# Regrouping of the probability-tile sums behind the softmax denominator, and their double buffer, in the full-attention phase

A Trainium2 kernel in raw Bass, reviewed for correctness before it was run.

## The reference

~~~python
import numpy as np
import jax
import jax.numpy as jnp
def _softmax(x, axis=-1):
    return jax.nn.softmax(x, axis=axis)
def _gelu(x):
    return jax.nn.gelu(x, approximate=True)
def _silu(x):
    return jax.nn.silu(x)
def _sigmoid(x):
    return jax.nn.sigmoid(x)
def _layernorm(x, axis=-1, eps=1e-5):
    m = jnp.mean(x, axis=axis, keepdims=True)
    v = jnp.var(x, axis=axis, keepdims=True)
    return (x - m) / jnp.sqrt(v + eps)
def _scatter_add(tgt, idx, src, axis=0):
    return tgt.at[idx].add(src)
def _segment_sum(src, seg, n):
    return jax.ops.segment_sum(src, seg, n)
kernel_name = 'mk_vit_tower_d1_tok_img256_03ee64'
def setup_inputs(seed: int = 0):
    np.random.seed(seed)
    _w = jnp.asarray
    def _rec_inputs():
        import jax
        import jax.numpy as jnp
        _rk = jax.random.key(seed)
        x = (-0.000209053 + 0.999977 * jax.random.normal(jax.random.fold_in(_rk, 1), (4, 256, 56, 56), jnp.float32))
        return x
    x = _rec_inputs()
    def _L0_tok_setup():
        import jax, jax.numpy as jnp
        import numpy as np
        B, EMB, HT, WD = (32, 256, 56, 56)
        NH, WS, SHIFTED = (8, 4, True)
        def _rel_indices(ws):
            coords = np.array([[i, j] for i in range(ws) for j in range(ws)])
            rel = coords[None, :, :] - coords[:, None, :] + ws - 1
            return jnp.asarray(rel)
        def _shift_masks(ws):
            m = np.zeros((ws * ws, ws * ws), np.float32)
            s = ws * (ws // 2)
            m[-s:, :-s] = -np.inf
            m[:-s, -s:] = -np.inf
            col = m.reshape(ws, ws, ws, ws).transpose(1, 0, 3, 2).reshape(ws * ws, ws * ws)
            return (jnp.asarray(m), jnp.asarray(col))
        key = jax.random.key(seed)
        ks = jax.random.split(key, 6)
        x = jax.random.normal(ks[0], (B, EMB, HT, WD), jnp.float32)
        s = 1.0 / np.sqrt(EMB)
        w1 = jax.random.uniform(ks[1], (3 * EMB, EMB), jnp.float32, -s, s)
        b1 = jax.random.uniform(ks[2], (3 * EMB,), jnp.float32, -s, s)
        w2 = jax.random.uniform(ks[3], (EMB, EMB), jnp.float32, -s, s)
        b2 = jax.random.uniform(ks[4], (EMB,), jnp.float32, -s, s)
        pos_emb = jax.random.normal(ks[5], (2 * WS - 1, 2 * WS - 1), jnp.float32)
        return {'x': x, 'w1': w1, 'b1': b1, 'w2': w2, 'b2': b2, 'pos_emb': pos_emb}
    _L0_tok_all = _L0_tok_setup()
    _L0_tok_in = {k: v for k, v in _L0_tok_all.items() if k in ('w1', 'b1', 'w2', 'b2', 'pos_emb', )}
    del _L0_tok_all
    def _L0_attn_setup():
        import jax, jax.numpy as jnp
        import numpy as np
        B, N, C, H = (4096, 64, 256, 8)
        key = jax.random.key(seed)
        ks = jax.random.split(key, 6)
        return {'x': jax.random.normal(ks[0], (B, N, C), dtype=jnp.float32), 'qkv_w': jax.random.normal(ks[1], (C, 3 * C), dtype=jnp.float32) * 0.02, 'qkv_b': jax.random.normal(ks[2], (3 * C,), dtype=jnp.float32) * 0.02, 'proj_w': jax.random.normal(ks[3], (C, C), dtype=jnp.float32) * 0.02, 'proj_b': jax.random.normal(ks[4], (C,), dtype=jnp.float32) * 0.02, 'rpb_table': jax.random.normal(ks[5], (2 * N - 1, H), dtype=jnp.float32) * 0.02}
    _L0_attn_all = _L0_attn_setup()
    _L0_attn_in = {k: v for k, v in _L0_attn_all.items() if k in ('qkv_w', 'qkv_b', 'proj_w', 'proj_b', 'rpb_table', )}
    del _L0_attn_all
    def _L0_ffn_setup():
        import jax, jax.numpy as jnp
        import numpy as np
        B, S, D = (8, 4096, 256)
        H = 4 * D
        CAPACITY = 0.5
        key = jax.random.key(seed)
        ks = jax.random.split(key, 6)
        x = jax.random.normal(ks[0], (B, S, D), dtype=jnp.float32)
        attention_mask = jnp.zeros((B, 1, 1, S), dtype=jnp.float32)
        wr = jax.random.normal(ks[1], (D, 1), dtype=jnp.float32) * 0.02
        br = jnp.zeros((1,), dtype=jnp.float32)
        w1 = jax.random.normal(ks[2], (D, H), dtype=jnp.float32) * 0.02
        b1 = jnp.zeros((H,), dtype=jnp.float32)
        w2 = jax.random.normal(ks[3], (H, D), dtype=jnp.float32) * 0.02
        b2 = jnp.zeros((D,), dtype=jnp.float32)
        return {'x': x, 'attention_mask': attention_mask, 'wr': wr, 'br': br, 'w1': w1, 'b1': b1, 'w2': w2, 'b2': b2}
    _L0_ffn_all = _L0_ffn_setup()
    _L0_ffn_in = {k: v for k, v in _L0_ffn_all.items() if k in ('attention_mask', 'wr', 'br', 'w1', 'b1', 'w2', 'b2', )}
    del _L0_ffn_all
    return {
        "x": x,
        "L0_tok_w1": _L0_tok_in["w1"],
        "L0_tok_b1": _L0_tok_in["b1"],
        "L0_tok_w2": _L0_tok_in["w2"],
        "L0_tok_b2": _L0_tok_in["b2"],
        "L0_tok_pos_emb": _L0_tok_in["pos_emb"],
        "L0_attn_qkv_w": _L0_attn_in["qkv_w"],
        "L0_attn_qkv_b": _L0_attn_in["qkv_b"],
        "L0_attn_proj_w": _L0_attn_in["proj_w"],
        "L0_attn_proj_b": _L0_attn_in["proj_b"],
        "L0_attn_rpb_table": _L0_attn_in["rpb_table"],
        "L0_ffn_attention_mask": _L0_ffn_in["attention_mask"],
        "L0_ffn_wr": _L0_ffn_in["wr"],
        "L0_ffn_br": _L0_ffn_in["br"],
        "L0_ffn_w1": _L0_ffn_in["w1"],
        "L0_ffn_b1": _L0_ffn_in["b1"],
        "L0_ffn_w2": _L0_ffn_in["w2"],
        "L0_ffn_b2": _L0_ffn_in["b2"],
    }
def reference(x, L0_tok_w1, L0_tok_b1, L0_tok_w2, L0_tok_b2, L0_tok_pos_emb, L0_attn_qkv_w, L0_attn_qkv_b, L0_attn_proj_w, L0_attn_proj_b, L0_attn_rpb_table, L0_ffn_attention_mask, L0_ffn_wr, L0_ffn_br, L0_ffn_w1, L0_ffn_b1, L0_ffn_w2, L0_ffn_b2):
    import jax
    import jax.numpy as jnp
    def _L0_tok_ref(x, w1, b1, w2, b2, pos_emb):
        import jax, jax.numpy as jnp
        import numpy as np
        B, EMB, HT, WD = (32, 256, 56, 56)
        NH, WS, SHIFTED = (8, 4, True)
        def _rel_indices(ws):
            coords = np.array([[i, j] for i in range(ws) for j in range(ws)])
            rel = coords[None, :, :] - coords[:, None, :] + ws - 1
            return jnp.asarray(rel)
        def _shift_masks(ws):
            m = np.zeros((ws * ws, ws * ws), np.float32)
            s = ws * (ws // 2)
            m[-s:, :-s] = -np.inf
            m[:-s, -s:] = -np.inf
            col = m.reshape(ws, ws, ws, ws).transpose(1, 0, 3, 2).reshape(ws * ws, ws * ws)
            return (jnp.asarray(m), jnp.asarray(col))
        b, c, ht, wd = x.shape
        ws, nh = (WS, NH)
        e = c // nh
        xt = x.reshape(b, c, ht * wd).transpose(0, 2, 1)
        qkv = xt @ w1.T + b1
        qkv = qkv.reshape(b, ht, wd, c, 3)
        if SHIFTED:
            qkv = jnp.roll(qkv, (-ws // 2, -ws // 2), axis=(1, 2))
        Wh, Ww = (ht // ws, wd // ws)
        qkv = qkv.reshape(b, Wh, ws, Ww, ws, e, nh, 3)
        qkv = qkv.transpose(0, 6, 1, 3, 2, 4, 5, 7).reshape(b, nh, Wh, Ww, ws * ws, e, 3)
        Q, K, V = (qkv[..., 0], qkv[..., 1], qkv[..., 2])
        scale = jnp.sqrt(jnp.float32(c / nh))
        wei = jnp.einsum('bhijpe,bhijqe->bhijpq', Q, K) / scale
        rel = _rel_indices(ws)
        wei = wei + pos_emb[rel[..., 0], rel[..., 1]]
        if SHIFTED:
            row_mask, col_mask = _shift_masks(ws)
            wei = wei.at[:, :, -1, :].add(row_mask)
            wei = wei.at[:, :, :, -1].add(col_mask)
        attn = jax.nn.softmax(wei, axis=-1)
        out = jnp.einsum('bhijpq,bhijqe->bhijpe', attn, V)
        out = out.reshape(b, nh, Wh, Ww, ws, ws, e)
        out = out.transpose(0, 2, 4, 3, 5, 1, 6).reshape(b, ht, wd, nh * e)
        out = out.reshape(b, ht * wd, c)
        return out @ w2.T + b2
    def _L0_attn_ref(x, qkv_w, qkv_b, proj_w, proj_b, rpb_table):
        import jax, jax.numpy as jnp
        import numpy as np
        B, N, C, H = (4096, 64, 256, 8)
        Bw, Nw, Cd = x.shape
        nh = rpb_table.shape[1]
        dh = Cd // nh
        scale = dh ** (-0.5)
        qkv = (x @ qkv_w + qkv_b).reshape(Bw, Nw, 3, nh, dh)
        q, k, v = (qkv[:, :, 0], qkv[:, :, 1], qkv[:, :, 2])
        attn = jnp.einsum('bnhd,bmhd->bhnm', q * scale, k)
        coords = jnp.arange(Nw)
        rel_idx = coords[:, None] - coords[None, :] + (Nw - 1)
        bias = jnp.transpose(rpb_table[rel_idx], (2, 0, 1))
        attn = jax.nn.softmax(attn + bias[None], axis=-1)
        out = jnp.einsum('bhnm,bmhd->bnhd', attn, v).reshape(Bw, Nw, Cd)
        return out @ proj_w + proj_b
    def _L0_ffn_ref(x, attention_mask, wr, br, w1, b1, w2, b2):
        import jax, jax.numpy as jnp
        import numpy as np
        B, S, D = (8, 4096, 256)
        H = 4 * D
        CAPACITY = 0.5
        b, s, d = x.shape
        weights = (jnp.einsum('bsd,do->bso', x, wr) + br)[..., 0]
        k = max(1, int(CAPACITY * s))
        kk = k - 1 if k > 1 else 1
        _, idx = jax.lax.top_k(weights, k)
        sel_idx = idx[:, :kk]
        sel = jnp.take_along_axis(x, sel_idx[:, :, None], axis=1)
        h = jax.nn.gelu(jnp.einsum('bkd,dh->bkh', sel, w1) + b1)
        y = jnp.einsum('bkh,hd->bkd', h, w2) + b2
        w_sel = jnp.take_along_axis(weights, sel_idx, axis=1)
        y = y * w_sel[..., None]
        batch_idx = jnp.arange(b)[:, None]
        processed = jnp.zeros_like(x).at[batch_idx, sel_idx].set(y)
        return processed + x
    h = _L0_tok_ref(x, L0_tok_w1, L0_tok_b1, L0_tok_w2, L0_tok_b2, L0_tok_pos_emb)
    h = h + _L0_attn_ref(_layernorm(h, axis=-1), L0_attn_qkv_w, L0_attn_qkv_b, L0_attn_proj_w, L0_attn_proj_b, L0_attn_rpb_table)
    h = h + _L0_ffn_ref(_layernorm(h, axis=-1), L0_ffn_attention_mask, L0_ffn_wr, L0_ffn_br, L0_ffn_w1, L0_ffn_b1, L0_ffn_w2, L0_ffn_b2)
    return h
_drawn_inputs = setup_inputs
def setup_inputs(seed=0):
    import zlib
    import numpy as np
    out = dict(_drawn_inputs(seed))
    spreads = {'L0_ffn_b1': (0.0, 0.8), 'L0_ffn_b2': (0.0, 0.341)}
    factors = {'L0_attn_rpb_table': 200.0}
    for name, (base, spread) in spreads.items():
        noise = np.random.default_rng([zlib.crc32(name.encode()), seed]).standard_normal(out[name].shape)
        drawn = base * np.exp(spread * noise) if base else spread * noise
        out[name] = jnp.asarray(drawn.astype(out[name].dtype))
    for name, factor in factors.items():
        out[name] = (out[name] * factor).astype(out[name].dtype)
    return out
~~~

## The kernel before

This version passed the check below.

Parts that the change does not touch are left out, as marked.

~~~python
from contextlib import ExitStack
import concourse.bass as bass
from concourse import mybir
ALU = mybir.AluOpType
ACT = mybir.ActivationFunctionType
AX = mybir.AxisListType
F32 = mybir.dt.float32
I32 = mybir.dt.int32
U32 = mybir.dt.uint32
F32R = mybir.dt.float32r
B = 4
C = 256
CT = C // 128
SIDE = 56
N = SIDE * SIDE
NH = 8
DH = C // NH
WS = 4
GROUP = SIDE // 2 * WS
UNIT = 2 * GROUP
UNITS = B * N // UNIT
HALFROW = SIDE // 2
CH = 448
CHUNKS = B * N // CH
PER_IMAGE = N // CH
QT = 112
NQ = CH // QT
G = 2
HG = NH // G
FIRST = 64
KT = 1 + (N - FIRST) // 128
SLOTS = 5
STACK = 3 * DH
HID = 4 * C
HT = HID // 128
KEEP = max(1, N // 2) - 1
REL = 127
NEG = -1.0e30
EPS = 1e-5
def view(dram, offset, dims):
    return bass.AP(dram.tensor, offset, dims)
BLK = 128
OWN, MORE = 4, 2
AHEAD = (OWN + MORE) * BLK
ONE = 1
# ... lines 46 to 53 left out
def setup_tables(nc, d):
    with ExitStack() as ctx:
        sb = lambda n, s, t=F32: ctx.enter_context(nc.sbuf_tensor(n, s, t))
        sem = lambda n: ctx.enter_context(nc.semaphore(n))
# ... lines 58 to 131 left out
class FirstPhase:
    def __init__(self, nc, ctx):
        sb = lambda n, s: ctx.enter_context(nc.sbuf_tensor(n, s, F32R))
        sem = lambda n: ctx.enter_context(nc.semaphore(n))
# ... lines 136 to 143 left out
def windows_and_qkv(nc, d, first):
    with ExitStack() as ctx:
        sb = lambda n, s, t=F32: ctx.enter_context(nc.sbuf_tensor(n, s, t))
        ps = lambda n, s: ctx.enter_context(nc.psum_tensor(n, s, F32))
        sems = []
        def sem(name):
            sems.append(ctx.enter_context(nc.semaphore(name)))
            return sems[-1]
        w = sb("w_qkv", [128, CT, 3 * C])
        bias_col = sb("bias_col", [128, 2 * CT])
# ... lines 154 to 161 left out
        logit = [sb(f"logit{i}", [GROUP, NH, GROUP]) for i in range(2)]
        prob = [sb(f"prob{i}", [GROUP, NH, GROUP]) for i in range(2)]
        probT = [sb(f"probT{i}", [GROUP, NH, GROUP]) for i in range(2)]
        top = [sb(f"top{i}", [GROUP, NH]) for i in range(2)]
# ... lines 166 to 207 left out
        SCALE = 1.0 / float(DH) ** 0.5
        QK = 2 * CT
        ROUNDS = UNITS // 2
# ... lines 211 to 219 left out
        def _(sp):
# ... lines 221 to 265 left out
            def first_phase(m, job):
                if m == ROUNDS - 1:
# ... lines 268 to 272 left out
                    elif job == 1:
                        first_corner()
                    else:
                        first_keys(job - 2)
                elif m == ROUNDS and job < 2:
# ... lines 278 to 371 left out
        def _(pe):
# ... lines 373 to 402 left out
            def turn(n, half):
# ... lines 404 to 406 left out
                for h in range(NH):
                    mm = nc.tensor.transpose(ps_t[0:GROUP, h // 4, (h % 4) * GROUP:(h % 4 + 1) * GROUP],
                                             prob[half][:, h, :], ident[0:GROUP, 0:GROUP])
                mm.then_inc(t_ready, 1)
            def weigh(n, u, half):
# ... lines 412 to 453 left out
            def one(m, units, norm, project, last=False):
# ... lines 455 to 457 left out
                if units:
                    scores(n, 0, 1)
                    if project:
                        pe.wait_ge(xT_kept, ONE + CT * before + 1)
                    else:
                        pe.wait_ge(v_kept, ONE + n + 1)
                    project_qk(n + 1, 1, 1, 0)
                if norm:
                    if project:
                        pe.wait_ge(xT_kept, ONE + CT * before + 2)
                    else:
                        pe.wait_ge(qk_kept, ONE + QK * (n + 1) + 2)
                    hidden(m - 1, 0, bank[1])
# ... lines 471 to 497 left out
                if project:
                    if not units:
                        if norm:
                            pe.wait_ge(h_kept, ONE + 2 * (m - 1) + 2)
                        else:
                            pe.wait_ge(full_ready, ONE + QK * before + 1)
                    project_2(before, 2, third)
# ... lines 505 to 560 left out
        def _(dve):
            dve.wait_ge(consts_in, ONE + 16 * (9 + 2 * CT))
            def logits(n, u, half):
                k = 2 * n + half
                dve.wait_ge(s_ready, ONE + k + 1)
                if u:
                    dve.wait_ge(odd_in, ONE + 16 * CT * (n + 1))
                table = (tab_odd if u else tab)[:, half, :, :].rearrange("p c k -> p (c k)")
                table = table.unsqueeze(1).broadcast_to([GROUP, 4, CT * GROUP])
                nc.vector.scalar_tensor_tensor(
# ... lines 571 to 679 left out
        def _(act):
            act.wait_ge(consts_in, ONE + 16 * (9 + 2 * CT))
            act.wait_ge(scaled, ONE + 1)
            FIRST_UNIT = 0
# ... lines 684 to 691 left out
            def exps(n, half):
                k = 2 * n + half
                act.wait_ge(shifted, ONE + k + 1)
                nc.scalar.activation(prob[half][:, :, :], logit[half][:, :, :], ACT.Exp).then_inc(prob_ready, 1)
            def keep_t(n, half):
                k = 2 * n + half
# ... lines 698 to 705 left out
            def keep(m, job, bank):
                act.wait_ge(q_ready, ONE + QK * m + job + 1)
                act.wait_ge(lo_ready, ONE + QK * m + job - job % 2)
                nc.scalar.activation(full[job % 2][:, :], bank[:, 0:CH], ACT.Identity, bias=bias_col2[:, job:job + 1],
                                     scale=SCALE if job < CT else 1.0).then_inc(full_ready, 1)
            def norm_rows(m):
                act.wait_ge(off_ready, ONE + m + 1)
# ... lines 713 to 741 left out
                if project:
                    keep(before, 2, third)
                if units and not last:
                    keep_qk(n + 1, 0, 1, 1)
                if project:
                    keep(before, 3, bank[0])
                if units:
                    keep_t(n, 0)
                if norm:
                    norm_rows(m - 1)
                if units:
                    exps(n, 1)
                    keep_sums(n, 0)
                    keep_t(n, 1)
                    if not last:
                        keep_qk(n + 2, 1, 0, 1)
                if norm:
                    keep_xT(m - 1)
                if units:
                    keep_sums(n, 1)
                    if not last:
                        exps(n + 1, 0)
            keep_qk(FIRST_UNIT, 0, 0, 0)
            keep_qk(FIRST_UNIT, 0, 1, 1)
            keep_qk(1, 1, 0, 1)
            exps(0, 0)
            rounds(act, one)
PHASES = B * G
GROUP_BLOCKS = [range(-(-7 * s // 2), -(-7 * (s + 1) // 2)) for s in range(PER_IMAGE)]
TILE_BLOCK = [7 * s // 2 for s in range(PER_IMAGE)]
MAX_EACH = HG * PER_IMAGE
SPILLS = [8, 24, 12, 28, 16, 32, 20]
TURN_AFTER = 3
SUM_TILES = [(1, 2, 3, 4)] + [(t, t + 1, t + 2) for t in range(5, 23, 3)] + [(23, 24)]
def max_entries():
    entries, ends = [], []
    for s, blocks in enumerate(GROUP_BLOCKS):
        entries += [("max", s, r, j, c) for r in blocks[:MORE] for j in range(HG) for c in range(PER_IMAGE)]
        for p in range(2):
            entries += [("max", s, r, j, c) for r in blocks[MORE:] for j in (2 * p, 2 * p + 1) for c in range(PER_IMAGE)]
            entries.append(("turn", s, p))
    for e in [e for e in entries if e[0] == "turn"]:
        at = entries.index(e)
        entries.remove(e)
        entries.insert(min(len(entries), at + TURN_AFTER), e)
    maxes, need = 0, [MAX_EACH * (blocks[-1] + 1) + spill for blocks, spill in zip(GROUP_BLOCKS, SPILLS)]
    need[-1] -= SPILLS[-1]
    for n, e in enumerate(entries):
        maxes += e[0] == "max"
        if maxes == need[len(ends)] and (n + 1 == len(entries) or entries[n + 1][0] == "max"):
            ends.append(n + 1)
    begins = [SPILLS[-1]] + ends[:-1]
    slots = [[(e, 0) for e in range(a, z)] for a, z in zip(begins, ends)]
    slots[-1] += [(e, 1) for e in range(SPILLS[-1])]
    return entries, slots
def full_attention(nc, d, first_phase):
    with ExitStack() as ctx:
        sb = lambda n, s, t=F32: ctx.enter_context(nc.sbuf_tensor(n, s, t))
        ps = lambda n, s: ctx.enter_context(nc.psum_tensor(n, s, F32))
        sems = []
        def sem(name):
            sems.append(ctx.enter_context(nc.semaphore(name)))
            return sems[-1]
        keys = [first_phase.keys, sb("keys1", [STACK + 1, HG, N], F32R)]
        queries = [first_phase.queries, sb("queries1", [STACK + 1, HG, AHEAD], F32R)]
        values = [sb(f"values{u}", [128, KT, HG * DH]) for u in range(2)]
        corner_hi, corner_lo = first_phase.corner_hi, first_phase.corner_lo
        prob = sb("prob3", [128, SLOTS, HG, CH])
        tile_sum = [sb(f"tile_sum{i}", [128, HG, CH]) for i in range(2)]
        ident_r = sb("ident_r", [128, 128], F32R)
        ones = sb("ones3", [128, 2, DH])
# ... lines 813 to 817 left out
        SB = 3
        MB = 3
# ... lines 820 to 835 left out
        HALVES = PER_IMAGE * PHASES
        TILES = HG * KT
        SUMS = len(SUM_TILES)
        D_ITEMS = SUMS + 1
        BEHIND = SLOTS - 1
        RECIPS = 8
        NORMALIZE_AT = 21
        ROUND = G * PER_IMAGE
        entries, slots = max_entries()
        ENTRIES = len(entries)
        assert ENTRIES % MB == 0
        ADDS = [len(tiles) - 1 for tiles in SUM_TILES]
        ADDS_HALF = sum(ADDS)
# ... lines 849 to 858 left out
                self.p = n * G + (G * q + self.g)
                self.u = self.g
                self.v = r % 2
                self.has_before = not (n is FIRST_ROUND and k == 0)
                self.has_next = not (n is FIRST_ROUND and k == HALVES - 1)
        FIRST_ROUND = 0
        def halves(engine, half):
            half(Half(FIRST_ROUND, 0))
            with engine.Fori(0, B - 1) as n:
                for k in range(1, ROUND + 1):
                    half(Half(n, k))
            for k in range((B - 1) * ROUND + 1, B * ROUND):
                half(Half(FIRST_ROUND, k))
        def after(x):
            n = Half(FIRST_ROUND, x.hm + 1)
            n.h = x.h + 1
            wraps = x.s == PER_IMAGE - 1
            n.p = x.p + int(wraps)
            n.b = x.b + int(wraps and x.g == 1)
            return n
        def last_phase(x):
            return isinstance(x.h, int) and x.h >= HALVES - PER_IMAGE
        def score_bank(hm, i):
            return (i + hm) % SB
        def bank_before(hm, i):
            if i >= SB:
                return i - SB + 1
            before = (hm - 1) % ROUND
            return max(k for k in range(TILES) if score_bank(before, k) == score_bank(hm, i)) + 1 - TILES
        def keys_of(t):
            return (0, FIRST) if t == 0 else (FIRST + 128 * (t - 1), 128)
        def entry_of_turn(s, p):
            return entries.index(("turn", s, p))
        def added(t):
            n = 0
            for tiles, adds in zip(SUM_TILES, ADDS):
                if t in tiles:
                    return n + max(1, tiles.index(t))
                n += adds
        @block.sync
        def _(sp):
            def load_keys(x, j):
                for row, part in ((0, 0), (DH, 1), (2 * DH, 0)):
                    sp.dma_start(keys[x.u][row:row + DH, j, :].bitcast(F32),
                                 d.k[x.g, part, j * DH:(j + 1) * DH, bass.ds(x.b * N, N)]).then_inc(k_in[x.u][j], 16)
            def load_values(x):
                cols = slice(x.g * HG * DH, (x.g + 1) * HG * DH)
                sp.dma_start(values[x.u][0:FIRST, 0, :], d.v_rows[x.b, 0:FIRST, cols]).then_inc(v_in[x.u], 16)
                sp.dma_start(values[x.u][:, 1:KT, :],
                             d.v_rows[x.b, FIRST:N, cols].rearrange("(t p) c -> p t c", p=128)).then_inc(v_in[x.u], 16)
            def load_queries(x):
                at = BLK * TILE_BLOCK[x.s]
                w = min(AHEAD, N - at)
                for pair in range(2):
                    rows = slice(2 * pair * DH, 2 * (pair + 1) * DH)
                    for row, part in ((0, 0), (DH, 0), (2 * DH, 1)):
                        sp.dma_start(queries[x.v][row:row + DH, 2 * pair:2 * pair + 2, 0:w].bitcast(F32),
                                     d.q[x.g, part, rows, bass.ds(x.b * N + at, w)].rearrange("(j d) n -> d j n", j=2)
                                     ).then_inc(q_in[x.v][pair], 16)
            def load_ahead(x):
                for row, part in ((0, 0), (DH, 0), (2 * DH, 1)):
                    sp.dma_start(queries[1 - x.v][row:row + DH, :, OWN * BLK:AHEAD].bitcast(F32),
                                 d.q[x.g, part, :, bass.ds(x.b * N, MORE * BLK)].rearrange("(j d) n -> d j n", j=HG)
                                 ).then_inc(ahead_in, 16)
            def load_corner(x):
                sp.dma_start(corner_hi[:, :, :].bitcast(F32), d.corner[x.g, :, 0]).then_inc(corner_in, 16)
                sp.dma_start(corner_lo[:, :, :].bitcast(F32), d.corner[x.g, :, 1]).then_inc(corner_in, 16)
# ... lines 926 to 952 left out
            def phase_after(x):
                y = Half(FIRST_ROUND, (x.hm // PER_IMAGE + 1) * PER_IMAGE)
                y.p, y.b = x.p + 1, x.b + x.g
                return y
            def half_before(x):
                y = Half(FIRST_ROUND, (x.hm - 1) % ROUND)
                y.h = x.h - 1
                y.b = x.b - int(x.hm == 0)
                return y
            first = Half(FIRST_ROUND, 0)
            load_values(first)
            for p in range(2):
                shifts(first, p)
            halves(sp, half)
            store(Half(FIRST_ROUND, HALVES - 1))
            for u in range(2):
                sp.wait_ge(out_out[u], ONE + 8 * HALVES)
        @block.gpsimd
        def _(pool):
            nc.gpsimd.memset(out[0][:, 0:128], 0.0).then_inc(id_zero, 1)
            pool.wait_ge(id_zero, ONE + 1)
            nc.gpsimd.affine_select(out=out[0][:, 0:128], in_=out[0][:, 0:128], compare_op=ALU.not_equal, fill=1.0,
                                    base=0, pattern=[[-1, 128]], channel_multiplier=1).then_inc(id_set, 1)
            pool.wait_ge(id_set, ONE + 1)
            nc.gpsimd.tensor_copy(ident_r[:, :], out[0][:, 0:128]).then_inc(idr_set, 1)
            pool.wait_ge(idr_set, ONE + 1)
            nc.gpsimd.memset(ones[:, 1, :], 1.0).then_inc(rows_set, 1)
            for u in range(2):
                pool.wait_ge(rows_set, ONE + u + 1)
                nc.gpsimd.memset(keys[u][STACK:STACK + 1, :, :].bitcast(F32), 1.0).then_inc(rows_set, 1)
            def normalize(h, v):
                pool.wait_ge(recip_done, ONE + RECIPS * (h + 1))
                nc.gpsimd.tensor_tensor(out[v][:, :], out[v][:, :], den[:, :], ALU.mult).then_inc(out_ready, 1)
            def half(x):
                n = 0
                for k, tiles in enumerate(SUM_TILES):
                    if x.has_before or k > 1:
                        pool.wait_ge(d_used, ONE + x.h * D_ITEMS + (k if k > 1 else k - 1))
                    for before, t in zip(tiles, tiles[1:]):
                        pool.wait_ge(exp_done, ONE + x.h * TILES + HG * (t + 1))
                        left = prob[:, before % SLOTS, :, :]
                        if before != tiles[0]:
                            pool.wait_ge(summed, ONE + x.h * ADDS_HALF + n)
                            left = tile_sum[k % 2][:, :, :]
                        nc.gpsimd.tensor_tensor(tile_sum[k % 2][:, :, :], left, prob[:, t % SLOTS, :, :],
                                                ALU.add).then_inc(summed, 1)
                        n += 1
                        if t == NORMALIZE_AT and x.has_before:
                            normalize(x.h - 1, 1 - x.v)
            half(Half(FIRST_ROUND, 0))
            half(Half(FIRST_ROUND, 1))
            with pool.Fori(1, HALVES // 2) as h:
                for v in range(2):
                    x = Half(FIRST_ROUND, 2 + v)
                    x.h = 2 * h + v
                    half(x)
            normalize(HALVES - 1, (HALVES - 1) % 2)
        @block.tensor
        def _(pe):
            pe.wait_ge(idr_set, ONE + 1)
            def score(x, t, j):
                at, k = keys_of(t)
                i = HG * t + j
                if t == 0 and j % 2 == 0:
                    pe.wait_ge(shift_in[j // 2], ONE + 32 * (x.h + 1))
                if x.has_before or i >= SB:
                    pe.wait_ge(exp_done, ONE + x.h * TILES + bank_before(x.hm, i))
                o = ps_s[0:k, score_bank(x.hm, i), :]
                last = t == KT - 1 and x.s == 0
                own = (CH * x.s) % BLK
                mm = nc.tensor.matmul(o[:, 0:CH], keys[x.u][:, j, at:at + k], queries[x.v][:, j, own:own + CH],
                                      start=True, stop=not last, skip_group_check=last)
                if last:
                    for part in (corner_hi, corner_lo):
                        mm = nc.tensor.matmul(o[:, 0:BLK], ident_r[:, :], part[:, j, :],
                                              start=False, stop=part is corner_lo, skip_group_check=True)
                mm.then_inc(s_ready, 1)
            def weigh(x, t):
                pe.wait_ge(exp_done, ONE + x.h * TILES + HG * (t + 1))
                if t == 0:
                    pe.wait_ge(o_kept, ONE + x.h)
                    if x.s == 0:
                        pe.wait_ge(v_in[x.u], ONE + 32 * (x.b + 1))
                for j in range(HG):
                    mm = nc.tensor.matmul(ps_o[j * DH:(j + 1) * DH, 0:CH], values[x.u][:, t, j * DH:(j + 1) * DH],
                                          prob[:, t % SLOTS, j, :], start=(t == 0), stop=(t == KT - 1))
                mm.then_inc(tile_used, 1)
            def total(x, k):
                if k == 0:
                    pe.wait_ge(den_kept, ONE + x.h)
                else:
                    pe.wait_ge(summed, ONE + x.h * ADDS_HALF + sum(ADDS[:k]))
                for j in range(HG):
                    moving = prob[:, 0, j, :] if k == 0 else tile_sum[(k - 1) % 2][:, j, :]
                    mm = nc.tensor.matmul(ps_d[j * DH:(j + 1) * DH, 0:CH], ones[:, int(k > 0), :], moving,
                                          start=(k == 0), stop=(k == SUMS))
                mm.then_inc(d_used, 1)
            def fill(y, e, next_phase):
                kind, group, *what = entries[e]
                p = y.p + next_phase
                if not (isinstance(p, int) and p == 0 and e < MB):
                    pe.wait_ge(m_used, ONE + ENTRIES * p + e - MB + 1)
                if kind == "turn":
                    pair, = what
                    pe.wait_ge(shift_ready, ONE + 2 * PER_IMAGE * p + 2 * group + pair + 1)
                    base = TILE_BLOCK[group]
                    nc.tensor.transpose(ps_m[0:8, e % MB, 0:BLK],
                                        shift[:, pair, base:base + 4, :].rearrange("q b j -> q (b j)"),
                                        ident_r[:, :].bitcast(F32)).then_inc(m_ready, 1)
                    return
                r, j, c = what
                u, v = (y.u + next_phase) % 2, (y.v + group + PER_IMAGE * next_phase - y.s) % 2
                very_first = isinstance(p, int) and p == 0 and group == 0
                ahead = r in GROUP_BLOCKS[group][:MORE] and not very_first
                if group == 0 and r == 0 and c == 0:
                    pe.wait_ge(k_in[u][j], ONE + 48 * (y.b + int(next_phase and y.g == 1) + 1))
                    if j == 0 and not very_first:
                        pe.wait_ge(ahead_in, ONE + 48 * p)
                if j % 2 == 0 and c == 0 and r == (0 if very_first else GROUP_BLOCKS[group][MORE]):
                    pe.wait_ge(q_in[v][j // 2], ONE + 24 * (y.h - y.v) + 48)
                tile = queries[1 - v if ahead else v]
                at = BLK * (OWN + r - GROUP_BLOCKS[group][0] if ahead else r - TILE_BLOCK[group])
                rows = min(BLK, N - BLK * r)
                corner = r == 0 and c == PER_IMAGE - 1
                if corner and j == 0:
                    pe.wait_ge(corner_in, ONE + 32 * (p + 1))
                o = ps_m[0:rows, e % MB, :]
# ... lines 1080 to 1089 left out
            bursts[HG * 4 + 3].append((total, 0, False))
            for k, tiles in enumerate(SUM_TILES):
                i = HG * tiles[-1] + 15
                while not bursts[i % TILES]:
# ... lines 1094 to 1097 left out
            def half(x):
                y = after(x)
                slot = [(e, n) for e, n in slots[y.s] if not (n and last_phase(y))] if x.has_next else []
                done = 0
                for i in range(TILES):
                    score(x, i // HG, i % HG)
                    while done < len(slot) and (done + 1) * TILES <= (i + 1) * len(slot):
                        fill(y, *slot[done])
                        done += 1
# ... lines 1107 to 1111 left out
            def before(x):
                y = Half(FIRST_ROUND, (x.hm - 1) % ROUND)
                y.h = x.h - 1
                return y
            for e in range(slots[0][-1][0] + 1):
                fill(Half(FIRST_ROUND, 0), e, 0)
# ... lines 1118 to 1127 left out
        def _(act):
# ... lines 1129 to 1132 left out
            def half(x):
                for t in range(KT):
                    at, k = keys_of(t)
                    act.wait_ge(tile_used, ONE + x.h * KT + t)
                    if t > SLOTS:
                        act.wait_ge(summed, ONE + x.h * ADDS_HALF + added(t - SLOTS))
                    elif t == SLOTS:
                        act.wait_ge(d_used, ONE + x.h * D_ITEMS + 1)
                    elif x.has_before:
                        act.wait_ge(summed, ONE + (x.h - 1) * ADDS_HALF + added(t + KT - SLOTS))
                    for j in range(HG):
                        i = HG * t + j
                        act.wait_ge(s_ready, ONE + x.h * TILES + i + 1)
                        nc.scalar.activation(prob[0:k, t % SLOTS, j, :], ps_s[0:k, score_bank(x.hm, i), 0:CH],
                                             ACT.Exp).then_inc(exp_done, 1)
                    if t == 3 and x.has_before:
# ... lines 1149 to 1152 left out
        def _(dve):
            def take(y, e, next_phase):
# ... lines 1155 to 1157 left out
                if kind == "turn":
                    pair, = what
                    dve.wait_ge(shift_in[pair], ONE + 32 * y.h)
                    nc.vector.tensor_copy(shift_rows[pair][:, :], ps_m[0:8, e % MB, 0:BLK]).then_inc(m_used, 1)
                    return
                r, j, c = what
                blocks = GROUP_BLOCKS[group]
# ... lines 1165 to 1167 left out
                if r == blocks[-1] and j % 2 == 1 and c == PER_IMAGE - 1:
                    pair = slice(j - 1, j + 1)
                    dve.wait_ge(m_used, ONE + ENTRIES * p + e + 1)
                    nc.vector.tensor_reduce(shift[:, j // 2, blocks[0]:blocks[-1] + 1, :].rearrange("q b j -> q j b"),
                                            tops[:, pair, 0:len(blocks), :],
                                            AX.X, ALU.max, negate=True).then_inc(shift_ready, 1)
            def keep_out(h, v):
# ... lines 1175 to 1183 left out
            KEEP_AT = 4
            RECIP_SCORES = [2 * HG * (k + 3) + HG for k in range(RECIPS)]
            def half(x):
                y = after(x)
                slot = [(e, n) for e, n in slots[y.s] if not (n and last_phase(y))] if x.has_next else []
                pieces = [scores * len(slot) // TILES for scores in RECIP_SCORES]
                for at in range(len(slot) + 1):
                    if at == KEEP_AT * int(x.has_next) and x.has_before:
                        keep_out(x.h - 1, 1 - x.v)
                    for piece in range(RECIPS):
                        if at == pieces[piece] and x.has_before:
                            recip(x.h - 1, piece)
                    if at < len(slot):
                        take(y, *slot[at])
            nc.vector.memset(tops[:, :, :, :], 0.0).then_inc(tops_set, 1)
# ... lines 1199 to 1201 left out
            for u in range(2):
                nc.vector.memset(values[u][FIRST:128, 0, :], 0.0).then_inc(ones_set, 1)
            nc.vector.memset(prob[FIRST:128, 0, :, :], 0.0).then_inc(ones_set, 1)
            dve.wait_ge(tops_set, ONE + 2)
            for e in range(slots[0][-1][0] + 1):
# ... lines 1207 to 1212 left out
PAY = C + 2
COEF, TOKEN = C, C + 1
TILES = N // QT
KEPT = KEEP + 1
ROWS = 128
UNIT_TILES = 4
FFN_TILES = [UNIT_TILES] * (B * KEPT // ROWS // UNIT_TILES) + [B * KEPT // ROWS % UNIT_TILES]
UNITS5 = len(FFN_TILES)
DIGIT = 4
BITS = [max(0, 31 - DIGIT * (k + 1)) for k in range(-(-31 // DIGIT))]
WAYS = 1 << DIGIT
STEPS = len(BITS) + 5
PAYS = 3
AROUND = 33
SPOTS_UP = 4
SPOTS_DOWN = 4
SPOTS = SPOTS_UP + SPOTS_DOWN
CHUNK_AT = [2 * m for m in range(16)] + [AROUND + 3 * k for k in range(CHUNKS - 16)]
SCALE_BEHIND, NORM_BEHIND, BASE_BEHIND, GATE_BEHIND = 2, 3, 4, 5
SEARCH_AFTER = [CHUNK_AT[PER_IMAGE * (b + 1) - 1] + GATE_BEHIND for b in range(B)]
def aside():
    half_at = {at + a: (m, a) for m, at in enumerate(CHUNK_AT) for a in range(2)}
    step_at, scatter_at, scattered = {}, {}, []
    for b in range(B):
        spot, s = SEARCH_AFTER[b], 0
        while s < STEPS:
            spot += 1
            for _ in range(2 if spot in half_at else 1):
                if s < STEPS:
                    step_at.setdefault(spot, []).append((b, s))
                    s += 1
        for i in range(TILES):
            spot += i % (4 if b == 0 else 3) == 0
            scatter_at.setdefault(spot, []).append((b, i))
        scattered.append(spot)
    return half_at, step_at, scatter_at, scattered
def gated_ffn(nc, d):
    with ExitStack() as ctx:
        sb = lambda n, s, t=F32: ctx.enter_context(nc.sbuf_tensor(n, s, t))
        ps = lambda n, s: ctx.enter_context(nc.psum_tensor(n, s, F32))
        sem = lambda n: ctx.enter_context(nc.semaphore(n))
        half_at, step_at, scatter_at, scattered = aside()
        chunk_at = {at: m for m, at in enumerate(CHUNK_AT)}
        UNIT_OF_IMAGE = B * KEPT // ROWS // UNIT_TILES // B
        assert 2 * KEPT == N and sum(FFN_TILES) * ROWS == B * KEPT
        def unit_spot(u, k):
            return AROUND + SPOTS_UP + SPOTS * u + k
        def images_of(u):
            return -(-(ROWS * UNIT_TILES * u + ROWS * FFN_TILES[u]) // KEPT)
        load_at = {}
        for u in range(UNITS5):
            at = scattered[images_of(u) - 1] + 1
            load_at.setdefault(max(at, unit_spot(u - 2, SPOTS_DOWN)) if u > 1 else at, []).append(u)
        END = unit_spot(UNITS5, 0)
        pay = sb("pay", [QT, PAYS * TILES, PAY])
# ... lines 1268 to 1292 left out
        digits = sb("digits", [QT, WAYS], I32)
        table = sb("table", [QT, len(BITS), WAYS], I32)
        positive = sb("positive", [QT, TILES])
        tally, sign, wanted, level, limit, spare = (
            sb(n, [QT, 1]) for n in ("tally", "sign", "wanted", "level", "limit", "spare"))
        sized, above, equal, fits, chosen, left, far, moved, slot = (
            sb(n, [QT, TILES]) for n in ("sized", "above", "equal", "fits", "chosen", "left", "far", "moved", "slot"))
        trial = sb("trial", [QT, WAYS], I32)
        reached = sb("reached", [QT, WAYS, TILES])
# ... lines 1302 to 1335 left out
        TALLY_STEP, FIRST_TRIAL, STEP_OPS = 2, 10, 6
        SPARE_STEP = FIRST_TRIAL + STEP_OPS * (len(BITS) - 1) + 7
        LAST_STEP = SPARE_STEP + 14
        def tiles_done(u):
            return sum(FFN_TILES[v] for v in range(u % 2, u + 1, 2))
        @block.sync
        def _(sp):
# ... lines 1343 to 1382 left out
            for i in range(2):
                sp.wait_ge(out_out[i], 16 * sum(FFN_TILES[i::2]))
        @block.gpsimd
        def _(pool):
# ... lines 1387 to 1431 left out
            def add_rows(u, half):
                for r in range(2 * half, min(2 * half + 2, FFN_TILES[u])):
                    pool.wait_ge(out_ready, UNIT_TILES * u + r + 1)
                    if r == 0:
                        for i in range(4):
                            done = len([m for m in range(PER_IMAGE * images_of(u)) if m % 4 == i])
                            pool.wait_ge(base_out[i], 16 * done)
                    nc.gpsimd.indirect_dma_start(
# ... lines 1440 to 1460 left out
        def _(pe):
# ... lines 1462 to 1474 left out
            def count(b, s):
                if s <= len(BITS):
                    what, at = (tally, TALLY_STEP) if s == 0 else (counts, FIRST_TRIAL + STEP_OPS * (s - 1))
                    pe.wait_ge(step, LAST_STEP * b + at)
                    mm = nc.tensor.matmul(ps_c[0:QT, 0:what.shape[-1]], ones[:, :], what[:, :], start=True, stop=True)
                elif s == len(BITS) + 1:
                    pe.wait_ge(step, LAST_STEP * b + SPARE_STEP)
                    nc.tensor.matmul(ps_c[0:QT, 0:1], ones[:, :], tally[:, :], start=True, stop=True)
                    mm = nc.tensor.matmul(ps_c[0:TILES, in_totals], equal[:, :], ones[:, :], start=True, stop=True)
                elif s == len(BITS) + 3:
                    pe.wait_ge(step, LAST_STEP * b + SPARE_STEP + 5)
                    mm = nc.tensor.matmul(ps_c[0:TILES, in_totals], chosen[:, :], ones[:, :], start=True, stop=True)
                else:
                    k = int(s == len(BITS) + 4)
                    pe.wait_ge(step, LAST_STEP * b + SPARE_STEP + (6 if k else 2))
                    nc.tensor.matmul(ps_c[0:QT, in_ranks], earlier[:, :], (equal, chosen)[k][:, :], start=True, stop=False)
                    mm = nc.tensor.matmul(ps_c[0:QT, in_ranks], totals[k][:, :], tiles_before[:, :], start=False, stop=True)
# ... lines 1492 to 1603 left out
        def _(dve):
# ... lines 1605 to 1659 left out
            def begin(b):
                if b == 0:
                    dve.wait_ge(tables_set, len(BITS) + 1)
                dve.wait_ge(gate_ready, PER_IMAGE * (b + 1))
                then(b, nc.vector.tensor_scalar(positive[:, :], gate[:, b, :], 0.0, None, ALU.is_ge))
                then(b, nc.vector.tensor_reduce(tally[:, :], positive[:, :], AX.X, ALU.add))
                assert done[b] == TALLY_STEP
            def search(b, s):
                dve.wait_ge(counted, STEPS * b + s + 1)
                if s == 0:
# ... lines 1670 to 1675 left out
                    trial_of(b, 0)
                elif s <= len(BITS):
                    then(b, nc.vector.tensor_scalar(passed[:, :], ps_c[0:QT, in_counts], wanted[:, 0:1], None, ALU.is_ge))
                    then(b, nc.vector.tensor_tensor(found[:, :], passed[:, :], trial[:, :].bitcast(F32), ALU.mult))
                    then(b, nc.vector.tensor_reduce(level[:, :], found[:, :], AX.X, ALU.max))
                    if s < len(BITS):
                        trial_of(b, s)
                        return
                    then(b, nc.vector.tensor_tensor(limit[:, :], level[:, :], sign[:, :], ALU.mult))
                    then(b, nc.vector.tensor_scalar(above[:, :], gate[:, b, :], limit[:, 0:1], None, ALU.is_gt))
                    then(b, nc.vector.tensor_reduce(tally[:, :], above[:, :], AX.X, ALU.add))
                    then(b, nc.vector.tensor_scalar(equal[:, :], gate[:, b, :], limit[:, 0:1], None, ALU.is_equal))
                    assert done[b] == SPARE_STEP
                elif s == len(BITS) + 1:
                    then(b, nc.vector.tensor_copy(totals[0][:, :], ps_c[0:TILES, in_totals]))
                    then(b, nc.vector.tensor_scalar(spare[:, :], ps_c[0:QT, 0:1], -1.0, float(KEEP), ALU.mult, ALU.add))
                elif s == len(BITS) + 2:
                    then(b, nc.vector.tensor_scalar(fits[:, :], ps_c[0:QT, in_ranks], spare[:, 0:1], None, ALU.is_lt))
                    then(b, nc.vector.tensor_tensor(fits[:, :], fits[:, :], equal[:, :], ALU.mult))
                    then(b, nc.vector.tensor_tensor(chosen[:, :], fits[:, :], above[:, :], ALU.add))
                    assert done[b] == SPARE_STEP + 5
                elif s == len(BITS) + 3:
                    then(b, nc.vector.tensor_copy(totals[1][:, :], ps_c[0:TILES, in_totals]))
                    at = b % PAYS * TILES
                    if b >= PAYS:
                        dve.wait_ge(rows_in_slots[b - PAYS], 16 * TILES)
                    then(b, nc.vector.tensor_tensor(pay[:, at:at + TILES, COEF], gate[:, b, :], chosen[:, :], ALU.mult))
                else:
                    ranks = ps_c[0:QT, in_ranks]
                    then(b, nc.vector.tensor_tensor(left[:, :], local[:, :], ranks, ALU.subtract))
# ... lines 1706 to 1766 left out
def vit_tower(nc, d):
    def scratch(name, shape, dt=F32):
        return nc.dram_tensor(name, shape, dt, kind="Internal").ap()
# ... lines 1770 to 1788 left out
def kernel(**inputs):
# ... lines 1790 to 1822 left out
    for name, a in arrays.items():
        a = np.ascontiguousarray(a)
        launch[f"in_{name}"] = a
        ap = nc.dram_tensor(f"in_{name}", a.shape, mb.dt.from_np(a.dtype), kind="ExternalInput").ap()
        d.__dict__[name] = ap
    d.out = nc.dram_tensor("out", (CHUNKS, CH, C), F32, kind="ExternalOutput").ap()
# ... lines 1829 to 1832 left out
~~~

## The change

The softmax denominator is built by GpSimd adding probability tiles into short sums, which TensorE then reduces with a matrix of ones. The change regroups tiles 1 to 24 from eight sums into seven, of sizes 4, 3, 4, 3, 3, 4, 3, so TensorE runs one reduction fewer per half. Seven is odd, so the two `tile_sum` buffers can no longer be picked by `k % 2`. `sum_of` adds the parity of the half, so the buffers keep alternating across the boundary between halves.

~~~diff
--- before.py
+++ after.py
@@ -771,9 +771,10 @@
 TILE_BLOCK = [7 * s // 2 for s in range(PER_IMAGE)]
 MAX_EACH = HG * PER_IMAGE
 SPILLS = [8, 24, 12, 28, 16, 32, 20]
 TURN_AFTER = 3
-SUM_TILES = [(1, 2, 3, 4)] + [(t, t + 1, t + 2) for t in range(5, 23, 3)] + [(23, 24)]
+SUM_SIZES = (4, 3, 4, 3, 3, 4, 3)
+SUM_TILES = [tuple(range(1 + sum(SUM_SIZES[:k]), 1 + sum(SUM_SIZES[:k + 1]))) for k in range(len(SUM_SIZES))]
 def max_entries():
     entries, ends = [], []
     for s, blocks in enumerate(GROUP_BLOCKS):
         entries += [("max", s, r, j, c) for r in blocks[:MORE] for j in range(HG) for c in range(PER_IMAGE)]
@@ -888,8 +889,10 @@
         def keys_of(t):
             return (0, FIRST) if t == 0 else (FIRST + 128 * (t - 1), 128)
         def entry_of_turn(s, p):
             return entries.index(("turn", s, p))
+        def sum_of(x, k):
+            return (SUMS * x.v + k) % 2
         def added(t):
             n = 0
             for tiles, adds in zip(SUM_TILES, ADDS):
                 if t in tiles:
@@ -992,10 +995,10 @@
                         pool.wait_ge(exp_done, ONE + x.h * TILES + HG * (t + 1))
                         left = prob[:, before % SLOTS, :, :]
                         if before != tiles[0]:
                             pool.wait_ge(summed, ONE + x.h * ADDS_HALF + n)
-                            left = tile_sum[k % 2][:, :, :]
-                        nc.gpsimd.tensor_tensor(tile_sum[k % 2][:, :, :], left, prob[:, t % SLOTS, :, :],
+                            left = tile_sum[sum_of(x, k)][:, :, :]
+                        nc.gpsimd.tensor_tensor(tile_sum[sum_of(x, k)][:, :, :], left, prob[:, t % SLOTS, :, :],
                                                 ALU.add).then_inc(summed, 1)
                         n += 1
                         if t == NORMALIZE_AT and x.has_before:
                             normalize(x.h - 1, 1 - x.v)
@@ -1042,9 +1045,9 @@
                     pe.wait_ge(den_kept, ONE + x.h)
                 else:
                     pe.wait_ge(summed, ONE + x.h * ADDS_HALF + sum(ADDS[:k]))
                 for j in range(HG):
-                    moving = prob[:, 0, j, :] if k == 0 else tile_sum[(k - 1) % 2][:, j, :]
+                    moving = prob[:, 0, j, :] if k == 0 else tile_sum[sum_of(x, k - 1)][:, j, :]
                     mm = nc.tensor.matmul(ps_d[j * DH:(j + 1) * DH, 0:CH], ones[:, int(k > 0), :], moving,
                                           start=(k == 0), stop=(k == SUMS))
                 mm.then_inc(d_used, 1)
             def fill(y, e, next_phase):
~~~

## The check

The check is the build for the chip, then a run in the instruction-level simulator with its race detector on. The run must end, and the outputs must be finite and agree with the reference within bounds. The ways it can end:

A. it passes
B. a data race: two accesses to the same memory (SBUF, PSUM or DRAM) that nothing orders, a PSUM bank conflict among them
C. a semaphore race: a wait that different increments can meet, or an increment or clear that is not ordered with a wait and can change what the wait sees
D. deadlock or hang: instructions wait on each other for ever, whether the build finds the cycle, the simulator stops, or the run times out
E. NaN or inf turns up in an output or on the way
F. wrong values: finite, but they differ from the reference by more than the check allows
G. a read of memory that was never written or still holds another tile's data, or an access out of bounds
H. the build refuses the kernel: no space, an operand or instruction that the hardware rules do not allow, or a check of the builder such as low-precision accumulation
I. the chip stops the program with an error

## The review, before the run

**Derived constants.** `KT` is 25, and `SUM_SIZES` adds up to 24. The groups are 1-4, 5-7, 8-11, 12-14, 15-17, 18-21 and 22-24. Each tile from 1 to 24 appears once, and tile 0 keeps its own `total(x, 0)`. `SUMS` goes from 8 to 7, `D_ITEMS` from 9 to 8, and `ADDS` becomes 3,2,3,2,2,3,2, so `ADDS_HALF` is 17. The visible waits all use these names.

**tile_sum, least trusted.** GpSimd writes it and TensorE reads it.
- Within a half, sum k reuses the buffer of sum k-2, which `total(x, k-1)` reads. That total brings `d_used` to `8h + k`, the value waited for when k > 1.
- For k = 0, the buffer must be that of sum 5 of the half before, read by total 6. The count is then `8(h-1) + 7 = 8h - 1`, matching `k - 1`.
- For k = 1, it must be that of sum 6, read by total 7. The count is `8h`, again matching.
- Parity: with v = 0, sums 0 and 1 use buffers 0 and 1. The half before has v = 1, and its sums 5 and 6 use 12 % 2 = 0 and 13 % 2 = 1.
- With v = 1, sums 0 and 1 use buffers 1 and 0. The half before used 1 and 0 for sums 5 and 6.
- `v` must equal h mod 2. `ROUND` is 14, `self.v = r % 2`, and Pool's loop steps by two with `x.h = 2 * h + v`. `before(x)` rebuilds `v` from `(x.hm - 1) % ROUND`, so a total carried into the next half picks the right buffer.

**Running add.** The Trainium skill's GPSIMD Engine Reference warns that consecutive Pool instructions are no barrier between the cores. Each in-place add here waits with `ONE + x.h * ADDS_HALF + n` for the one before it. TensorE waits for `sum(ADDS[:k])`, which is 3, 5, 8, 10, 12, 15, 17, the end of each sum.

**prob ring.** ScalarE overwrites tile t-5 after `added(t - SLOTS)`. For the wrap, `added(20..24)` is 14, 15, 16, 16, 17, and each add named is the one that reads that tile. Slot 0 holding tile 0 is still guarded by `d_used >= 8h + 1`. `tile_used` is untouched.

**Order of totals.** The placement starts at `HG * tiles[-1] + 15`, giving 31, 43, 59, 71, 83, 99 and 111, after total 0 at 19. The last falls in the next half, nominally at 11, and has the same starting index as before. The search for a non-empty burst is partly hidden. The positions rise, so total k stays the (k+1)-th increment of its half, provided the last lands before 19 as it did.

**Deadlock.** Total 6 at 99 needs the add of tile 21, which needs exp 21, scored by position 87. Sum 5 needs total 4, at 71. Sum 4 starts at tile 15 and needs total 3 at 59, which is tile 14; ScalarE can reach tile 19 before it needs sum 4's first add. Sum 6 starts at 22 and needs total 5 at 83. In the next half, sum 0 needs total 6 at 99 and sum 1 needs total 7 near 111. No cycle appears.

**Normalization.** `NORMALIZE_AT` is 21 and is tested only on `tiles[1:]`. Tile 21 is the last member of 18-21, so it runs exactly once in each half that has a half before it. Its `recip_done` wait comes after the `summed` increment that total 6 needs, so it cannot block that total. Two adds still follow it before the last total, so any ordering of `den` carried through `summed` remains.

**PSUM and numerics.** `start=(k == 0)` and `stop=(k == SUMS)` still bracket one group per head in `ps_d`, and `den_kept` guards reuse. Only the fp32 addition order changes. Shapes and allocation are unchanged.

**Remaining doubt.** Hidden code might hold the old count of nine or the old parity. The visible users of these counts take them by name.

Chances: A 93%, B 2%, C 0.5%, D 2%, E 0.5%, F 1%, G 0.5%, H 0.4%, I 0.1%.

Forecast: A

## The result

The version passed the check. It also gave the right result on a Trainium2 chip.

## An earlier try

An earlier version of this change failed with a data race:

~~~text
RaceCondition: Single-core race (core 0)
WRITE(tile_sum0) without proper synchronization with prior op READ(tile_sum0) which is PE instruction #5645, but this WRITE is only synchronized with PE instructions through #5643.
Prior Instruction I-5112 :  PE Matmult wait:S[summed]>=R[PE_tmp_5109] out=[dt.float32@ps_d_set:[[512, 32], [1, 448]]] in=[dt.float32@tile_sum0_set:[[1792, 128], [1, 448]], dt.float32@ones3_set+32:[[64, 128], [1, 32]]] start_tensor_calc=False stop_tensor_calc=True tile_size=(128, 32) tile_position=(0, 0) 
Current Instruction I-3830 :  PL TensorTensor wait:S[exp_done]>=113 out=[dt.float32@tile_sum0_set:[[1792, 128], [1, 1792]]] in=[dt.float32@prob3_set+1792:[[8960, 128], [1, 1792]], dt.float32@prob3_set+3584:[[8960, 128], [1, 1792]]] op=AluOpType.add  update:S[summed]++1
~~~

From that version to this one:

~~~diff
--- before.py
+++ after.py
@@ -884,18 +884,20 @@
         def bank_before(hm, i):
             if i >= SB:
                 return i - SB + 1
             before = (hm - 1) % ROUND
             return max(k for k in range(TILES) if score_bank(before, k) == score_bank(hm, i)) + 1 - TILES
         def keys_of(t):
             return (0, FIRST) if t == 0 else (FIRST + 128 * (t - 1), 128)
         def entry_of_turn(s, p):
             return entries.index(("turn", s, p))
+        def sum_of(x, k):
+            return (SUMS * x.v + k) % 2
         def added(t):
             n = 0
             for tiles, adds in zip(SUM_TILES, ADDS):
                 if t in tiles:
                     return n + max(1, tiles.index(t))
                 n += adds
         @block.sync
         def _(sp):
             def load_keys(x, j):
@@ -988,20 +990,20 @@
                 n = 0
                 for k, tiles in enumerate(SUM_TILES):
                     if x.has_before or k > 1:
                         pool.wait_ge(d_used, ONE + x.h * D_ITEMS + (k if k > 1 else k - 1))
                     for before, t in zip(tiles, tiles[1:]):
                         pool.wait_ge(exp_done, ONE + x.h * TILES + HG * (t + 1))
                         left = prob[:, before % SLOTS, :, :]
                         if before != tiles[0]:
                             pool.wait_ge(summed, ONE + x.h * ADDS_HALF + n)
-                            left = tile_sum[k % 2][:, :, :]
-                        nc.gpsimd.tensor_tensor(tile_sum[k % 2][:, :, :], left, prob[:, t % SLOTS, :, :],
+                            left = tile_sum[sum_of(x, k)][:, :, :]
+                        nc.gpsimd.tensor_tensor(tile_sum[sum_of(x, k)][:, :, :], left, prob[:, t % SLOTS, :, :],
                                                 ALU.add).then_inc(summed, 1)
                         n += 1
                         if t == NORMALIZE_AT and x.has_before:
                             normalize(x.h - 1, 1 - x.v)
             half(Half(FIRST_ROUND, 0))
             half(Half(FIRST_ROUND, 1))
             with pool.Fori(1, HALVES // 2) as h:
                 for v in range(2):
                     x = Half(FIRST_ROUND, 2 + v)
@@ -1038,19 +1040,19 @@
                     mm = nc.tensor.matmul(ps_o[j * DH:(j + 1) * DH, 0:CH], values[x.u][:, t, j * DH:(j + 1) * DH],
                                           prob[:, t % SLOTS, j, :], start=(t == 0), stop=(t == KT - 1))
                 mm.then_inc(tile_used, 1)
             def total(x, k):
                 if k == 0:
                     pe.wait_ge(den_kept, ONE + x.h)
                 else:
                     pe.wait_ge(summed, ONE + x.h * ADDS_HALF + sum(ADDS[:k]))
                 for j in range(HG):
-                    moving = prob[:, 0, j, :] if k == 0 else tile_sum[(k - 1) % 2][:, j, :]
+                    moving = prob[:, 0, j, :] if k == 0 else tile_sum[sum_of(x, k - 1)][:, j, :]
                     mm = nc.tensor.matmul(ps_d[j * DH:(j + 1) * DH, 0:CH], ones[:, int(k > 0), :], moving,
                                           start=(k == 0), stop=(k == SUMS))
                 mm.then_inc(d_used, 1)
             def fill(y, e, next_phase):
                 kind, group, *what = entries[e]
                 p = y.p + next_phase
                 if not (isinstance(p, int) and p == 0 and e < MB):
                     pe.wait_ge(m_used, ONE + ENTRIES * p + e - MB + 1)
                 if kind == "turn":
~~~

## Which parts matter

Each of these was run through the same check:

- the change without its part at lines 775 to 775 (from `SUM_TILES = [(1, 2, 3, 4)] + [(t, t + 1, t + 2) for t in range(5, 23, `) of the kernel before: passed the check
- the change without its part at lines 996 to 997 (from `left = tile_sum[k % 2][:, :, :]`) of the kernel before: failed with a data race ("RaceCondition: Single-core race (core 0) / WRITE(tile_sum0) without proper synchronization with prior op READ(tile_sum0) which is PE instruction #5645, but this WRITE is only synchronized with PE instructions through #5643. / Prior Instruction I-5112 :  PE Matmult wait:S[summed]>=R[PE_tmp_5109] out=[dt.float32@ps_d_set:[[512, 32], [1, 448]]] in=[dt.float32@tile_sum0_set:[[1792, 128], [1, 448]], dt.float32@ones3_set+32:[[64, 128], [1, 32]]] start_tensor_calc=False stop_tensor_calc=True tile_size=(128, 32) tile_position=(0, 0) ")

## Why

**tile_sum across the half boundary.** This is the riskiest place. GpSimd writes the buffers and TensorE reads them in `total`. Of Pool's waits before a sum, the one that counts the totals reading the buffer is `pool.wait_ge(d_used, ONE + x.h * D_ITEMS + (k if k > 1 else k - 1))`; the `exp_done` wait counts exponentials.

With seven sums, `D_ITEMS` is 8. For k = 0 the wait asks for 8h - 1 past the base. That covers the half before through total 6, which reads sum 5, but not total 7, which reads sum 6. So sum 0 must take the buffer of the previous sum 5.

`return (SUMS * x.v + k) % 2` gives that:
- With v = 0, sum 0 gets buffer 0. In the previous half (v = 1), sum 5 had (7 + 5) % 2 = 0.
- With v = 1, sum 0 gets buffer 1. In the previous half (v = 0), sum 5 had 5 % 2 = 1.

Sum 1 waits for 8h, which covers total 7, and takes the buffer of sum 6.

**The earlier try shows the slip.** It kept `k % 2` with seven sums. Sum 6 and the next half's sum 0 then both use `tile_sum0`, and the wait stops one total short.

The tool text matches. `S[exp_done]>=113` is 1 + 100·1 + 4·3, which is half 1, t = 2. The inputs lie at offsets 1792 and 3584 of prob3, slots 1 and 2, so this is sum 0's first add. The prior matmul has `stop_tensor_calc=True`, which `stop=(k == SUMS)` sets only for the last total.

**Writer and reader must share the rule.** The run that kept `k % 2` on Pool's two lines, with `sum_of` still in `total`, failed with the same race. Total 7 of half 0 reads buffer 6 % 2 = 0, and Pool's sum 0 of half 1 again writes buffer 0. In half 0 both rules pick the same buffers, so this race does not itself show the mismatch; by the code the two rules name different buffers in the halves with v = 1, such as half 1.

The run that kept the old `SUM_TILES` passed. With eight sums, `SUMS * x.v` is even, `sum_of` reduces to `k % 2`, and `D_ITEMS` is 9. So it is the odd count that needs the parity term.

**Parity source.** `self.v = r % 2` tracks the half only because a round holds an even number of halves: `ROUND = G * PER_IMAGE` is 14. On Pool, `x.h = 2 * h + v` keeps them in step. On TensorE, `before(x)` takes `(x.hm - 1) % ROUND`, so a total carried into the next half and called with it (the call is in lines left out) has its own half's v.

**prob ring.** ScalarE waits on `added(t - SLOTS)`, or on `added(t + KT - SLOTS)` across the boundary. Both derive from `SUM_TILES` and `ADDS`. For tiles 20 to 24 `added` gives 14, 15, 16, 16, 17, in each case the add that reads that tile. The old grouping's counts, 14, 14, 15, 16, 16, would have named an add too early for tiles 21, 22 and 24 (not run).

**Normalization.** `if t == NORMALIZE_AT` is tested only for members after the first of a sum. Tile 21 ends 18-21, so it fires once in each half that has a half before it. A regrouping that made 21 the first tile of a sum would skip `normalize` inside `half` (not run).

**Not settled.** No run leaves out the `total` line alone. The final burst placement is partly in lines left out, so the passing run rather than the visible code closes it. Nothing shows whether one fewer reduction saves time, or why this order of sizes was chosen.

## On a chip

A simulator pass leaves open whether the chip's engines keep the modelled order; here a Trainium2 run also gave the right result. `total` increments `d_used` only on the last of four matmuls, and the Trainium skill's TensorE page says matmuls start and finish in program order, so that increment covers all four. Speed on the chip rests on nothing shown.

## The review in hindsight

The review forecast A, and A was the result. The step that decided it was working the k = 0 wait out as `8h - 1`, so that the buffer "must be that of sum 5 of the half before", and then checking `sum_of` for both values of v. The earlier try failed exactly where that condition is broken.

It also checked that v follows h on Pool and TensorE, the two engines that use `sum_of`, including totals carried over by `before(x)`, on which the `sum_of` argument depends. Its closing doubt, that hidden code might hold the old count of nine or the old parity, is answered by the pass.

One small omission: it did not say why a single `d_used` increment on the last of four matmuls covers the earlier three. This changed nothing in the forecast. No real flaw appears.

## What to carry to other kernels

When the number of items per trip of a double-buffered loop turns from even to odd, an index of the form `k % 2` stops alternating at the trip boundary. Recompute which reader the first item's wait covers, and compare it with the buffer that item overwrites. Change the buffer rule in the writer and the reader together: here the old rule on the writer alone raced just as it did on both. If a parity flag stands in for the trip number, check that its period is even and that work carried over into the next trip keeps its own parity.
